# A change to a kernel

A Trainium2 kernel in Tile. Each change is traced through the code before it is run; then its result is given, and at the end why.

## The reference

~~~python
import numpy as np
import jax
import jax.numpy as jnp
def _softmax(x, axis=-1):
    return jax.nn.softmax(x, axis=axis)
def _gelu(x):
    return jax.nn.gelu(x, approximate=True)
def _silu(x):
    return jax.nn.silu(x)
def _sigmoid(x):
    return jax.nn.sigmoid(x)
def _layernorm(x, axis=-1, eps=1e-05):
    m = jnp.mean(x, axis=axis, keepdims=True)
    v = jnp.var(x, axis=axis, keepdims=True)
    return (x - m) / jnp.sqrt(v + eps)
def _scatter_add(tgt, idx, src, axis=0):
    return tgt.at[idx].add(src)
def _segment_sum(src, seg, n):
    return jax.ops.segment_sum(src, seg, n)
kernel_name = 'mk_sandwich_d1_jaxref_r8_e0248d'
def setup_inputs(seed: int=0):
    np.random.seed(seed)
    _w = jnp.asarray
    def _L0_attn_setup():
        import jax, jax.numpy as jnp
        import numpy as np
        B, T, C = (4, 512, 128)
        key = jax.random.key(seed)
        ks = jax.random.split(key, 6)
        s = 1.0 / np.sqrt(C)
        x = jax.random.normal(ks[0], (B, T, C), dtype=jnp.float32)
        Wi = jax.random.uniform(ks[1], (C, C), jnp.float32, -s, s)
        bi = jax.random.uniform(ks[2], (C,), jnp.float32, -s, s)
        Wr = jax.random.uniform(ks[3], (C, C), jnp.float32, -s, s)
        br = jax.random.uniform(ks[4], (C,), jnp.float32, -s, s)
        cap_lambda = jax.random.uniform(ks[5], (1,), jnp.float32, 0.9, 0.999)
        return {'x': x, 'Wi': Wi, 'bi': bi, 'Wr': Wr, 'br': br, 'cap_lambda': cap_lambda}
    _L0_attn_in = _L0_attn_setup()
    def _L0_ffn_setup():
        import jax, jax.numpy as jnp
        import numpy as np
        E = 32
        K = 4
        H = 128
        I = 96
        ROUTED_SCALING_FACTOR = 1.0
        key = jax.random.key(seed)
        k0, k1, k2, k3, k4, k5 = jax.random.split(key, 6)
        return {'hidden_states': jax.random.normal(k0, (1, 256, H), jnp.float32), 'gate_w': jax.random.normal(k1, (E, H), jnp.float32) * 0.02, 'w1': jax.random.normal(k2, (E, H, I), jnp.float32) * 0.02, 'w3': jax.random.normal(k3, (E, H, I), jnp.float32) * 0.02, 'w2': jax.random.normal(k4, (E, I, H), jnp.float32) * 0.02, 'e_bias': jax.random.normal(k5, (E,), jnp.float32) * 0.02}
    _L0_ffn_in = _L0_ffn_setup()
    _d = {'L0_attn_x': _L0_attn_in['x'], 'L0_attn_Wi': _L0_attn_in['Wi'], 'L0_attn_bi': _L0_attn_in['bi'], 'L0_attn_Wr': _L0_attn_in['Wr'], 'L0_attn_br': _L0_attn_in['br'], 'L0_attn_cap_lambda': _L0_attn_in['cap_lambda'], 'L0_ffn_gate_w': _L0_ffn_in['gate_w'], 'L0_ffn_w1': _L0_ffn_in['w1'], 'L0_ffn_w3': _L0_ffn_in['w3'], 'L0_ffn_w2': _L0_ffn_in['w2'], 'L0_ffn_e_bias': _L0_ffn_in['e_bias']}
    _x0 = _d['L0_attn_x']
    _d['L0_attn_x'] = jax.random.normal(jax.random.fold_in(jax.random.key(seed), 1), (16, 256, 128), dtype=_x0.dtype)
    del _x0
    return _d
def reference(L0_attn_x, L0_attn_Wi, L0_attn_bi, L0_attn_Wr, L0_attn_br, L0_attn_cap_lambda, L0_ffn_gate_w, L0_ffn_w1, L0_ffn_w3, L0_ffn_w2, L0_ffn_e_bias):
    def _L0_attn_ref(x, Wi, bi, Wr, br, cap_lambda):
        import jax, jax.numpy as jnp
        import numpy as np
        B, T, C = (4, 512, 128)
        it = jax.nn.sigmoid(jnp.einsum('btc,dc->btd', x, Wi) + bi)
        rt = jax.nn.sigmoid(jnp.einsum('btc,dc->btd', x, Wr) + br)
        at = jnp.exp(-8.0 * jax.nn.softplus(cap_lambda) * rt)
        gx = jnp.sqrt(1.0 - at ** 2) * (it * x)
        def step(h, inp):
            a, g = inp
            h = a * h + g
            return (h, h)
        _, ys = jax.lax.scan(step, jnp.zeros((x.shape[0], x.shape[2]), x.dtype), (jnp.swapaxes(at, 0, 1), jnp.swapaxes(gx, 0, 1)))
        return jnp.swapaxes(ys, 0, 1)
    def _L0_ffn_ref(hidden_states, gate_w, w1, w3, w2, e_bias):
        import jax, jax.numpy as jnp
        import numpy as np
        E = 32
        K = 4
        H = 128
        I = 96
        ROUTED_SCALING_FACTOR = 1.0
        orig_shape = hidden_states.shape
        x = hidden_states.reshape(-1, orig_shape[-1])
        T = x.shape[0]
        router_logits = x @ gate_w.T
        scores = jax.nn.sigmoid(router_logits.astype(jnp.float32))
        _, topk_ids = jax.lax.top_k(scores + e_bias[None, :], K)
        topk_w = jnp.take_along_axis(scores, topk_ids, axis=1)
        topk_w = topk_w / jnp.sum(topk_w, axis=1, keepdims=True)
        combine = jnp.zeros((T, E), jnp.float32).at[jnp.arange(T)[:, None], topk_ids].add(topk_w)
        g = jnp.einsum('th,ehi->tei', x, w1)
        u = jnp.einsum('th,ehi->tei', x, w3)
        a = jax.nn.silu(g) * u * combine[:, :, None].astype(x.dtype)
        out = jnp.einsum('tei,eih->th', a, w2)
        out = out * ROUTED_SCALING_FACTOR
        return out.reshape(orig_shape)
    x = L0_attn_x
    x = x + _layernorm(_L0_attn_ref(_layernorm(x, axis=-1), L0_attn_Wi, L0_attn_bi, L0_attn_Wr, L0_attn_br, L0_attn_cap_lambda), axis=-1)
    x = x + _layernorm(_L0_ffn_ref(_layernorm(x, axis=-1), L0_ffn_gate_w, L0_ffn_w1, L0_ffn_w3, L0_ffn_w2, L0_ffn_e_bias), axis=-1)
    return x
_drawn_inputs = setup_inputs
def setup_inputs(seed=0):
    import zlib
    import numpy as np
    out = dict(_drawn_inputs(seed))
    spreads = {}
    factors = {'L0_attn_br': 4.451}
    for name, (base, spread) in spreads.items():
        noise = np.random.default_rng([zlib.crc32(name.encode()), seed]).standard_normal(out[name].shape)
        drawn = base * np.exp(spread * noise) if base else spread * noise
        out[name] = jnp.asarray(drawn.astype(out[name].dtype))
    for name, factor in factors.items():
        out[name] = (out[name] * factor).astype(out[name].dtype)
    return out
~~~

## The kernel

This version passes the check below.

~~~python
from contextlib import ExitStack
import concourse.bass as bass
import concourse.tile as tile
from concourse import mybir
from concourse.masks import make_identity
from concourse._compat import with_exitstack
F32 = mybir.dt.float32
BF16 = mybir.dt.bfloat16
AF = mybir.ActivationFunctionType
ALU = mybir.AluOpType
AX = mybir.AxisListType
P = 128
EPS = 1e-5
TOPK = 4
LAG = 2
@with_exitstack
def tile_gated_scan_then_moe(
    ctx: ExitStack,
    tc: tile.TileContext,
    x: bass.AP,
    Wi: bass.AP,
    bi: bass.AP,
    Wr: bass.AP,
    br: bass.AP,
    cap_lambda: bass.AP,
    gate_w: bass.AP,
    w1: bass.AP,
    w3: bass.AP,
    w2: bass.AP,
    e_bias: bass.AP,
    out: bass.AP,
):
    nc = tc.nc
    B, T, C = x.shape
    E, H, I = w1.shape
    NB = E * I // P
    TPC = 4
    CH = TPC * P
    NCHUNK = B * T // CH
    SEQS = CH // T
    assert C == P and H == P and E * I % P == 0 and CH % T == 0 and 3 * E <= P
    x_rows = x.rearrange("b t c -> (b t) c").rearrange("(n p) c -> p n c", p=P)
    out_rows = out.rearrange("b t c -> (b t) c").rearrange("(n p) c -> p n c", p=P)
    const = ctx.enter_context(tc.tile_pool(name="const", bufs=1))
    work = ctx.enter_context(tc.tile_pool(name="work", bufs=2))
    small = ctx.enter_context(tc.tile_pool(name="small", bufs=3))
    hid = ctx.enter_context(tc.tile_pool(name="hid", bufs=4))
    ps_f = ctx.enter_context(tc.tile_pool(name="ps_f", bufs=5, space=bass.MemoryType.PSUM))
    ps_o = ctx.enter_context(tc.tile_pool(name="ps_o", bufs=1, space=bass.MemoryType.PSUM))
    ps_m = ctx.enter_context(tc.tile_pool(name="ps_m", bufs=2, space=bass.MemoryType.PSUM))
    def misc_psum(name, dtype=F32):
        return ps_m.tile([P, CH], dtype, tag="misc", name=name)
    x_all = const.tile([P, NCHUNK * TPC, C], F32, name="x_all")
    w1_sb = const.tile([P, E, I], F32, name="w1_sb")
    w3_sb = const.tile([P, E, I], F32, name="w3_sb")
    w2_sb = const.tile([P, NB, H], F32, name="w2_sb")
    wi_in = const.tile([P, C], F32, name="wi_in")
    wr_in = const.tile([P, C], F32, name="wr_in")
    gw_in = const.tile([E, H], F32, name="gw_in")
    bi_sb = const.tile([P, 1], F32, name="bi_sb")
    br_sb = const.tile([P, 1], F32, name="br_sb")
    cap = const.tile([P, 1], F32, name="cap")
    eb = const.tile([P, 1, E], F32, name="eb")
    def load_x(c):
        nc.sync.dma_start(
            out=x_all[:, c * TPC : (c + 1) * TPC, :],
            in_=x_rows[:, c * TPC : (c + 1) * TPC, :],
        )
    load_x(0)
    nc.scalar.dma_start(out=wi_in, in_=Wi)
    nc.scalar.dma_start(out=wr_in, in_=Wr)
    nc.scalar.dma_start(out=cap, in_=cap_lambda.partition_broadcast(P))
    nc.scalar.dma_start(out=bi_sb, in_=bi.rearrange("(p o) -> p o", o=1))
    nc.scalar.dma_start(out=br_sb, in_=br.rearrange("(p o) -> p o", o=1))
    nc.scalar.dma_start(out=gw_in, in_=gate_w)
    nc.scalar.dma_start(out=eb[:, 0, :], in_=e_bias.partition_broadcast(P))
    w2_rows = w2.rearrange("e i h -> (e i) h").rearrange("(k p) h -> p k h", p=P)
    PIECES = 4
    for s in range(PIECES):
        es = slice(s * E // PIECES, (s + 1) * E // PIECES)
        ks = slice(s * NB // PIECES, (s + 1) * NB // PIECES)
        nc.sync.dma_start(out=w1_sb[:, es, :], in_=w1[es].rearrange("e h i -> h e i"))
        nc.scalar.dma_start(out=w3_sb[:, es, :], in_=w3[es].rearrange("e h i -> h e i"))
        nc.sync.dma_start(out=w2_sb[:, ks, :], in_=w2_rows[:, ks, :])
    for c in range(1, NCHUNK):
        load_x(c)
    w1_f = w1_sb.rearrange("h e i -> h (e i)")
    w3_f = w3_sb.rearrange("h e i -> h (e i)")
    ident = const.tile([P, P], F32, name="ident")
    make_identity(nc, ident)
    ident_b = const.tile([P, P], BF16, name="ident_b")
    make_identity(nc, ident_b)
    eps_t = const.tile([P, 1], F32, name="eps_t")
    nc.gpsimd.memset(eps_t, EPS)
    carry = const.tile([P, TPC, E], F32, name="carry")
    nc.gpsimd.memset(carry, 1.0)
    nc.gpsimd.memset(carry[:, :, 0:1], 0.0)
    spread = const.tile([3 * E, NB * P], BF16, name="spread")
    nc.gpsimd.memset(spread[0:E, :], 1.0)
    nc.gpsimd.affine_select(
        out=spread[0:E, :], in_=spread[0:E, :], compare_op=ALU.is_ge, fill=0.0,
        base=0, pattern=[[1, NB * P]], channel_multiplier=-I,
    )
    nc.gpsimd.affine_select(
        out=spread[0:E, :], in_=spread[0:E, :], compare_op=ALU.is_ge, fill=0.0,
        base=I - 1, pattern=[[-1, NB * P]], channel_multiplier=I,
    )
    nc.gpsimd.tensor_copy(spread[E : 2 * E, :], spread[0:E, :])
    nc.gpsimd.tensor_copy(spread[2 * E : 3 * E, :], spread[0:E, :])
    wiT = const.tile([P, C], F32, name="wiT")
    wrT = const.tile([P, C], F32, name="wrT")
    gwT = const.tile([P, E], F32, name="gwT")
    for dst, src, rows in ((wiT, wi_in, P), (wrT, wr_in, P), (gwT, gw_in, E)):
        pt = misc_psum("wT_ps")
        nc.tensor.transpose(pt[:, :rows], src, ident[:rows, :rows])
        nc.scalar.copy(dst, pt[:, :rows])
    decay = const.tile([P, 1], F32, name="decay")
    nabs = const.tile([P, 1], F32, name="nabs")
    nc.vector.tensor_scalar(nabs, cap, -1.0, None, ALU.mult)
    nc.vector.tensor_tensor(nabs, nabs, cap, ALU.min)
    y = const.tile([P, 1], F32, name="y")
    nc.scalar.activation(y, nabs, AF.Exp)
    u = const.tile([P, 1], F32, name="u")
    nc.vector.tensor_scalar(u, y, 1.0, None, ALU.add)
    um1 = const.tile([P, 1], F32, name="um1")
    nc.vector.tensor_scalar(um1, u, 1.0, None, ALU.subtract)
    isz = const.tile([P, 1], F32, name="isz")
    nc.vector.tensor_scalar(isz, um1, 0.0, None, ALU.is_equal)
    lnu = const.tile([P, 1], F32, name="lnu")
    nc.scalar.activation(lnu, u, AF.Ln)
    nc.vector.tensor_tensor(lnu, lnu, isz, ALU.add)
    nc.vector.tensor_tensor(um1, um1, isz, ALU.add)
    nc.vector.reciprocal(um1, um1)
    nc.vector.tensor_tensor(y, y, um1, ALU.mult)
    nc.vector.tensor_tensor(y, y, lnu, ALU.mult)
    nc.vector.tensor_scalar(decay, cap, 0.0, None, ALU.max)
    nc.vector.tensor_tensor(decay, decay, y, ALU.add)
    nc.vector.tensor_scalar(decay, decay, -8.0, None, ALU.mult)
    def layernorm(dst, src, name):
        stats = small.tile([P, TPC, 6], F32, tag="stats", name=f"st_{name}")
        mv = small.tile([P, TPC, 2], F32, tag="mv", name=f"mv_{name}")
        for j in range(TPC):
            nc.vector.bn_stats(stats[:, j, :], src[:, j, :])
        for j in range(TPC):
            nc.vector.bn_aggr(mv[:, j, :], stats[:, j, :])
        rstd = small.tile([P, TPC], F32, tag="rstd", name=f"rs_{name}")
        nc.scalar.activation(rstd, mv[:, :, 1], AF.Sqrt, bias=eps_t)
        yield
        nc.vector.reciprocal(rstd, rstd)
        for j in range(TPC):
            nc.vector.tensor_scalar(
                dst[:, j, :], src[:, j, :], mv[:, j, 0:1], rstd[:, j : j + 1],
                ALU.subtract, ALU.mult,
            )
        yield
    def swap(dst, src, name):
        pt = misc_psum(f"sw_{name}")
        for j in range(TPC):
            nc.tensor.transpose(pt[:, j * P : (j + 1) * P], src[:, j, :], ident)
        nc.scalar.copy(dst, pt)
        yield
    def mix(c, got):
        xc = x_all[:, c * TPC : (c + 1) * TPC, :]
        xn = work.tile([P, TPC, C], F32, tag="xn", name=f"xn_{c}")
        yield from layernorm(xn, xc, f"a{c}")
        xnT = work.tile([P, CH], F32, tag="xnT", name=f"xnT_{c}")
        yield from swap(xnT, xn, f"a{c}")
        gates = []
        for wT, b_sb, n in ((wiT, bi_sb, "i"), (wrT, br_sb, "r")):
            pg = misc_psum(f"p{n}_{c}")
            nc.tensor.matmul(pg, lhsT=wT, rhs=xnT, start=True, stop=True)
            gate = work.tile([P, CH], F32, tag=f"g{n}", name=f"g{n}_{c}")
            nc.scalar.activation(gate, pg, AF.Sigmoid, bias=b_sb)
            gates.append(gate)
        it, rt = gates
        yield
        nc.gpsimd.tensor_tensor(it, it, xnT, ALU.mult)
        at = work.tile([P, CH], F32, tag="at", name=f"at_{c}")
        nc.scalar.activation(at, rt, AF.Exp, scale=decay)
        yield
        root = work.tile([P, CH], F32, tag="root", name=f"root_{c}")
        nc.vector.scalar_tensor_tensor(root, at, -1.0, at, ALU.mult, ALU.mult)
        nc.vector.tensor_scalar(root, root, 1.0, 0.0, ALU.add, ALU.max)
        nc.scalar.activation(root, root, AF.Sqrt)
        yield
        nc.gpsimd.tensor_tensor(root, root, it, ALU.mult)
        yield
        hs = work.tile([P, TPC, P], F32, tag="hs", name=f"hs_{c}")
        hs_f = hs.rearrange("d n t -> d (n t)")
        for s in range(SEQS):
            ss = slice(s * T, (s + 1) * T)
            nc.vector.tensor_tensor_scan(
                hs_f[:, ss], at[:, ss], root[:, ss], 0.0, ALU.mult, ALU.add
            )
        yield
        pt = misc_psum(f"back_{c}")
        for j in range(TPC):
            nc.tensor.transpose(pt[:, j * P : (j + 1) * P], hs[:, j, :], ident)
        x1 = work.tile([P, TPC, C], F32, tag="x1", name=f"x1_{c}", bufs=3)
        yield from layernorm(x1, pt.rearrange("p (n c) -> p n c", n=TPC), f"b{c}")
        nc.gpsimd.tensor_tensor(x1, x1, xc, ALU.add)
        yield
        hn = work.tile([P, TPC, C], F32, tag="xn", name=f"hn_{c}")
        yield from layernorm(hn, x1, f"c{c}")
        hT = work.tile([P, CH], F32, tag="hT", name=f"hT_{c}")
        yield from swap(hT, hn, f"c{c}")
        pl = misc_psum(f"pl_{c}")
        for j in range(TPC):
            nc.tensor.matmul(
                pl[:, j * E : (j + 1) * E], lhsT=hT[:, j * P : (j + 1) * P], rhs=gwT,
                start=True, stop=True,
            )
        scores = small.tile([P, TPC, E], F32, tag="scores", name=f"sc_{c}")
        nc.scalar.activation(scores.rearrange("p n e -> p (n e)"), pl[:, : TPC * E], AF.Sigmoid)
        yield
        sel = small.tile([P, TPC, E], F32, tag="sel", name=f"sel_{c}")
        nc.vector.tensor_tensor(sel, scores, eb.to_broadcast([P, TPC, E]), ALU.add)
        top = small.tile([P, TPC, 8], F32, tag="top", name=f"top_{c}")
        for j in range(TPC):
            nc.vector.max(top[:, j, :], sel[:, j, :])
        least = top[:, :, TOPK - 1 : TOPK].to_broadcast([P, TPC, E])
        chosen = small.tile([P, TPC, E], F32, tag="chosen", name=f"ch_{c}")
        nc.vector.tensor_tensor(chosen, sel, least, ALU.is_gt)
        tied = small.tile([P, TPC, E], F32, tag="tied", name=f"tied_{c}")
        nc.vector.tensor_tensor(tied, sel, least, ALU.is_equal)
        room = small.tile([P, TPC, 1], F32, tag="room", name=f"room_{c}")
        nc.vector.tensor_reduce(room[:, :, 0], chosen, AX.X, ALU.add)
        nc.vector.tensor_scalar(room, room, -1.0, float(TOPK), ALU.mult, ALU.add)
        rank = small.tile([P, TPC, E], F32, tag="rank", name=f"rank_{c}")
        nc.vector.tensor_tensor_scan(
            rank.rearrange("p n e -> p (n e)"), carry.rearrange("p n e -> p (n e)"),
            tied.rearrange("p n e -> p (n e)"), 0.0, ALU.mult, ALU.add,
        )
        nc.vector.tensor_tensor(rank, rank, room.to_broadcast([P, TPC, E]), ALU.is_le)
        nc.vector.tensor_tensor(tied, tied, rank, ALU.mult)
        nc.vector.tensor_tensor(chosen, chosen, tied, ALU.add)
        yield
        comb = small.tile([P, TPC, E], F32, tag="comb", name=f"comb_{c}")
        nc.vector.tensor_tensor(comb, chosen, scores, ALU.mult)
        total = small.tile([P, TPC, 1], F32, tag="total", name=f"tot_{c}")
        nc.vector.tensor_reduce(total[:, :, 0], comb, AX.X, ALU.add)
        nc.vector.reciprocal(total, total)
        nc.vector.tensor_tensor(comb, comb, total.to_broadcast([P, TPC, E]), ALU.mult)
        parts = small.tile([P, TPC, 3, E], BF16, tag="parts", name=f"parts_{c}")
        nc.vector.tensor_copy(parts[:, :, 0, :], comb)
        nc.vector.tensor_tensor(comb, comb, parts[:, :, 0, :], ALU.subtract)
        nc.vector.tensor_copy(parts[:, :, 1, :], comb)
        nc.vector.tensor_tensor(parts[:, :, 2, :], comb, parts[:, :, 1, :], ALU.subtract)
        yield
        pc = misc_psum(f"pc_{c}", BF16)
        for j in range(TPC):
            nc.tensor.transpose(
                pc[: 3 * E, j * P : (j + 1) * P],
                parts[:, j, :, :].rearrange("p s e -> p (s e)"), ident_b,
            )
        combT = work.tile([3 * E, CH], BF16, tag="combT", name=f"combT_{c}")
        nc.scalar.copy(combT, pc[: 3 * E, :])
        got[c] = (x1, hT, combT)
        yield
    def finish(c, acc, x1):
        ffT = work.tile([P, TPC, P], F32, tag="ffT", name=f"ffT_{c}")
        nc.scalar.copy(ffT.rearrange("h n t -> h (n t)"), acc)
        yield
        pt = misc_psum(f"ff_{c}")
        for j in range(TPC):
            nc.tensor.transpose(pt[:, j * P : (j + 1) * P], ffT[:, j, :], ident)
        res = work.tile([P, TPC, C], F32, tag="res", name=f"res_{c}")
        yield from layernorm(res, pt.rearrange("p (n c) -> p n c", n=TPC), f"d{c}")
        nc.gpsimd.tensor_tensor(res, res, x1, ALU.add)
        nc.sync.dma_start(out=out_rows[:, c * TPC : (c + 1) * TPC, :], in_=res)
        yield
    def experts(c, hT, combT, beside):
        acc = ps_o.tile([P, CH], F32, tag="acc", name=f"acc_{c}")
        acts = {}
        def down(k):
            nc.tensor.matmul(
                acc, lhsT=w2_sb[:, k, :], rhs=acts.pop(k), start=(k == 0), stop=(k == NB - 1)
            )
        for k in range(NB):
            ks = slice(k * P, (k + 1) * P)
            pg = ps_f.tile([P, CH], F32, tag="f", name=f"pg_{c}_{k}")
            nc.tensor.matmul(pg, lhsT=w1_f[:, ks], rhs=hT, start=True, stop=True)
            pu = ps_f.tile([P, CH], F32, tag="f", name=f"pu_{c}_{k}")
            nc.tensor.matmul(pu, lhsT=w3_f[:, ks], rhs=hT, start=True, stop=True)
            pw = ps_f.tile([P, CH], F32, tag="f", name=f"pw_{c}_{k}")
            nc.tensor.matmul(pw, lhsT=spread[:, ks], rhs=combT, start=True, stop=True)
            if k >= LAG:
                down(k - LAG)
            a = hid.tile([P, CH], F32, tag="a", name=f"a_{c}_{k}")
            nc.scalar.activation(a, pg, AF.Silu)
            nc.vector.tensor_tensor(a, a, pu, ALU.mult)
            nc.vector.tensor_tensor(a, a, pw, ALU.mult)
            acts[k] = a
            next(beside, None)
        for k in range(NB - LAG, NB):
            down(k)
        return acc
    def in_turn(*generators):
        for g in generators:
            yield from g
    ready = {}
    for _ in mix(0, ready):
        pass
    last = None
    for c in range(NCHUNK):
        x1, hT, combT = ready.pop(c)
        todo = [finish(*last)] if last else []
        if c + 1 < NCHUNK:
            todo.append(mix(c + 1, ready))
        beside = in_turn(*todo)
        acc = experts(c, hT, combT, beside)
        for _ in beside:
            pass
        last = (c, acc, x1)
    for _ in finish(*last):
        pass
_INS = [
    "L0_attn_x", "L0_attn_Wi", "L0_attn_bi", "L0_attn_Wr", "L0_attn_br", "L0_attn_cap_lambda",
    "L0_ffn_gate_w", "L0_ffn_w1", "L0_ffn_w3", "L0_ffn_w2", "L0_ffn_e_bias",
]
_OUTS = [((16, 256, 128), "float32")]
def kernel(**inputs):
    import numpy as _np
    import concourse.bacc as _bacc
    import concourse.tile as _tile
    from concourse import mybir as _mybir
    from concourse.bass_utils import run_bass_kernel_spmd as _run
    nc = _bacc.Bacc("TRN2", target_bir_lowering=False, num_devices=1)
    arrays, args = {}, []
    for name in _INS:
        a = _np.ascontiguousarray(inputs[name])
        arrays[f"in_{name}_dram"] = a
        args.append(nc.dram_tensor(f"in_{name}_dram", a.shape, _mybir.dt.from_np(a.dtype), kind="ExternalInput").ap())
    for i, (shape, dtype) in enumerate(_OUTS):
        dt = _mybir.dt.from_np(_np.dtype(dtype))
        args.append(nc.dram_tensor(f"out_{i}_dram", shape, dt, kind="ExternalOutput").ap())
    with _tile.TileContext(nc) as tc:
        tile_gated_scan_then_moe(tc, *args)
    r = _run(nc, [arrays], core_ids=[0])
    got = tuple(r.results[0][f"out_{i}_dram"] for i in range(len(_OUTS)))
    return got[0]
~~~

## The check

Each version is built for the chip and then run in the instruction-level simulator with its race detector on. The run must end, and the outputs must be finite and agree with the reference within bounds. A version can fail by a data race, a semaphore race, a deadlock, NaN or inf, wrong values, a read of memory that it has not written, or a refusal by the build. The simulator fills memory that was never written with NaN and refuses most reads of bytes that still belong to an earlier tile. Tile gives a tile its slot at its first write; tiles of one tag take their slots in the order in which the code first writes them, while other ready work may be reordered; a deadlock over slots is found when the kernel is built. The race detector takes semaphore waits and drains, with what follows from them, as order. Queue order serves between TensorE's matmuls and transposes, except in the row-tile case below; on another engine it does not order a compute instruction's write after an earlier compute instruction's read, whatever the distance. It also counts as data races, when nothing orders them, two engines on one PSUM bank and 32-partition quadrant, reads included; two matmuls from different row tiles of one tiling mode into one bank and quadrant; and two Pool instructions in which different Q7 cores both read or both write the same 16 partitions, the cores being counted from each operand's start partition. A wait on an engine's compute instruction covers its earlier compute instructions. Most reads of SBUF or PSUM bytes last written under another tensor's name are refused, padding included.

## Change 1, to the kernel above

~~~diff
--- before.py
+++ after.py
@@ -6,13 +6,17 @@
 from concourse._compat import with_exitstack
 F32 = mybir.dt.float32
 BF16 = mybir.dt.bfloat16
+I32 = mybir.dt.int32
+U32 = mybir.dt.uint32
 AF = mybir.ActivationFunctionType
 ALU = mybir.AluOpType
 AX = mybir.AxisListType
+ET = mybir.EngineType
 P = 128
 EPS = 1e-5
-TOPK = 4
-LAG = 2
+K = 4
+NGROUP = 2
+NOWHERE = 1.0e6
 @with_exitstack
 def tile_gated_scan_then_moe(
     ctx: ExitStack,
@@ -33,27 +37,41 @@
     nc = tc.nc
     B, T, C = x.shape
     E, H, I = w1.shape
-    NB = E * I // P
+    N = B * T
     TPC = 4
     CH = TPC * P
-    NCHUNK = B * T // CH
+    TG = N // NGROUP
+    NC = TG // CH
+    NT = TG // P
     SEQS = CH // T
-    assert C == P and H == P and E * I % P == 0 and CH % T == 0 and 3 * E <= P
+    NB = TG * K // P + E - 1
+    ST = TG + P
+    RW = H + K + 1
+    QB = 4
+    assert C == P and H == P and CH % T == 0
     x_rows = x.rearrange("b t c -> (b t) c").rearrange("(n p) c -> p n c", p=P)
     out_rows = out.rearrange("b t c -> (b t) c").rearrange("(n p) c -> p n c", p=P)
+    rows_in = [
+        nc.dram_tensor(f"rows_in_{g}", (E * ST + P, RW), F32, kind="Internal").ap()
+        for g in range(NGROUP)
+    ]
+    rows_out = [
+        nc.dram_tensor(f"rows_out_{g}", (K * TG, H), F32, kind="Internal").ap()
+        for g in range(NGROUP)
+    ]
     const = ctx.enter_context(tc.tile_pool(name="const", bufs=1))
     work = ctx.enter_context(tc.tile_pool(name="work", bufs=2))
     small = ctx.enter_context(tc.tile_pool(name="small", bufs=3))
-    hid = ctx.enter_context(tc.tile_pool(name="hid", bufs=4))
-    ps_f = ctx.enter_context(tc.tile_pool(name="ps_f", bufs=5, space=bass.MemoryType.PSUM))
-    ps_o = ctx.enter_context(tc.tile_pool(name="ps_o", bufs=1, space=bass.MemoryType.PSUM))
+    blk = ctx.enter_context(tc.tile_pool(name="blk", bufs=3))
     ps_m = ctx.enter_context(tc.tile_pool(name="ps_m", bufs=2, space=bass.MemoryType.PSUM))
+    ps_t = ctx.enter_context(tc.tile_pool(name="ps_t", bufs=2, space=bass.MemoryType.PSUM))
+    ps_g = ctx.enter_context(tc.tile_pool(name="ps_g", bufs=2, space=bass.MemoryType.PSUM))
+    ps_y = ctx.enter_context(tc.tile_pool(name="ps_y", bufs=2, space=bass.MemoryType.PSUM))
     def misc_psum(name, dtype=F32):
         return ps_m.tile([P, CH], dtype, tag="misc", name=name)
-    x_all = const.tile([P, NCHUNK * TPC, C], F32, name="x_all")
-    w1_sb = const.tile([P, E, I], F32, name="w1_sb")
-    w3_sb = const.tile([P, E, I], F32, name="w3_sb")
-    w2_sb = const.tile([P, NB, H], F32, name="w2_sb")
+    x_all = const.tile([P, N // P, C], F32, name="x_all")
+    w13 = const.tile([P, E + 1, 2 * I], F32, name="w13")
+    w2_sb = const.tile([I, E + 1, H], F32, name="w2_sb")
     wi_in = const.tile([P, C], F32, name="wi_in")
     wr_in = const.tile([P, C], F32, name="wr_in")
     gw_in = const.tile([E, H], F32, name="gw_in")
@@ -74,39 +92,49 @@
     nc.scalar.dma_start(out=br_sb, in_=br.rearrange("(p o) -> p o", o=1))
     nc.scalar.dma_start(out=gw_in, in_=gate_w)
     nc.scalar.dma_start(out=eb[:, 0, :], in_=e_bias.partition_broadcast(P))
-    w2_rows = w2.rearrange("e i h -> (e i) h").rearrange("(k p) h -> p k h", p=P)
+    for c in range(1, N // CH):
+        load_x(c)
     PIECES = 4
     for s in range(PIECES):
         es = slice(s * E // PIECES, (s + 1) * E // PIECES)
-        ks = slice(s * NB // PIECES, (s + 1) * NB // PIECES)
-        nc.sync.dma_start(out=w1_sb[:, es, :], in_=w1[es].rearrange("e h i -> h e i"))
-        nc.scalar.dma_start(out=w3_sb[:, es, :], in_=w3[es].rearrange("e h i -> h e i"))
-        nc.sync.dma_start(out=w2_sb[:, ks, :], in_=w2_rows[:, ks, :])
-    for c in range(1, NCHUNK):
-        load_x(c)
-    w1_f = w1_sb.rearrange("h e i -> h (e i)")
-    w3_f = w3_sb.rearrange("h e i -> h (e i)")
+        nc.sync.dma_start(out=w13[:, es, 0:I], in_=w1[es].rearrange("e h i -> h e i"))
+        nc.sync.dma_start(out=w13[:, es, I : 2 * I], in_=w3[es].rearrange("e h i -> h e i"))
+        nc.sync.dma_start(out=w2_sb[:, es, :], in_=w2[es].rearrange("e i h -> i e h"))
     ident = const.tile([P, P], F32, name="ident")
     make_identity(nc, ident)
-    ident_b = const.tile([P, P], BF16, name="ident_b")
-    make_identity(nc, ident_b)
     eps_t = const.tile([P, 1], F32, name="eps_t")
     nc.gpsimd.memset(eps_t, EPS)
-    carry = const.tile([P, TPC, E], F32, name="carry")
-    nc.gpsimd.memset(carry, 1.0)
-    nc.gpsimd.memset(carry[:, :, 0:1], 0.0)
-    spread = const.tile([3 * E, NB * P], BF16, name="spread")
-    nc.gpsimd.memset(spread[0:E, :], 1.0)
+    nc.gpsimd.memset(w13[:, E, :], 0.0)
+    nc.gpsimd.memset(w2_sb[:, E, :], 0.0)
+    ones = const.tile([P, P], BF16, name="ones")
+    nc.gpsimd.memset(ones, 1.0)
+    before = const.tile([P, P], BF16, name="before")
     nc.gpsimd.affine_select(
-        out=spread[0:E, :], in_=spread[0:E, :], compare_op=ALU.is_ge, fill=0.0,
-        base=0, pattern=[[1, NB * P]], channel_multiplier=-I,
+        out=before, in_=ones, compare_op=ALU.is_gt, fill=0.0,
+        base=0, pattern=[[1, P]], channel_multiplier=-1,
     )
-    nc.gpsimd.affine_select(
-        out=spread[0:E, :], in_=spread[0:E, :], compare_op=ALU.is_ge, fill=0.0,
-        base=I - 1, pattern=[[-1, NB * P]], channel_multiplier=I,
-    )
-    nc.gpsimd.tensor_copy(spread[E : 2 * E, :], spread[0:E, :])
-    nc.gpsimd.tensor_copy(spread[2 * E : 3 * E, :], spread[0:E, :])
+    def iota(name, parts, pattern, base=0, mult=0):
+        n = 1
+        for _, count in pattern:
+            n *= count
+        t = const.tile([parts, n], F32, name=name)
+        nc.gpsimd.iota(
+            t, pattern=pattern, base=base, channel_multiplier=mult,
+            allow_small_or_imprecise_dtypes=True,
+        )
+        return t
+    expert_of = iota("expert_of", P, [[1, E]])
+    room_of = iota("room_of", P, [[ST, E]])
+    kth = iota("kth", P, [[TG, K]])
+    token_of = iota("token_of", P, [[P, NT]], mult=1)
+    part_of = iota("part_of", P, [[0, 1]], mult=1)
+    block_of = iota("block_of", E, [[1, NB]])
+    slot_of = iota("slot_of", P, [[P, NB]], mult=1)
+    first_of = iota("first_of", E, [[P, NB]])
+    own_room = iota("own_room", E, [[0, 1]], mult=ST)
+    unused = iota("unused", P, [[0, 1]], base=E * ST, mult=1)
+    zeros = const.tile([P, RW], F32, name="zeros")
+    nc.gpsimd.memset(zeros, 0.0)
     wiT = const.tile([P, C], F32, name="wiT")
     wrT = const.tile([P, C], F32, name="wrT")
     gwT = const.tile([P, E], F32, name="gwT")
@@ -159,7 +187,22 @@
             nc.tensor.transpose(pt[:, j * P : (j + 1) * P], src[:, j, :], ident)
         nc.scalar.copy(dst, pt)
         yield
-    def mix(c, got):
+    filled = [const.tile([P, E], F32, name=f"filled_{g}") for g in range(NGROUP)]
+    share = [const.tile([P, NT, K], F32, name=f"share_{g}") for g in range(NGROUP)]
+    sent = [[] for _ in range(NGROUP)]
+    back = [[] for _ in range(NGROUP)]
+    for g in range(NGROUP):
+        nc.gpsimd.tensor_copy(filled[g], room_of)
+        sent[g].append(nc.sync.dma_start(out=rows_in[g][E * ST :, :], in_=zeros))
+    def after(ins, others):
+        for o in others:
+            tc.add_manual_dep(
+                ins.ins, o.ins.name,
+                mybir.DependencyInfo(mybir.DependencyClass.Sync, mybir.DependencyReason.DATA),
+                reason="rows in DRAM",
+            )
+    def mix(g, cg):
+        c = g * NC + cg
         xc = x_all[:, c * TPC : (c + 1) * TPC, :]
         xn = work.tile([P, TPC, C], F32, tag="xn", name=f"xn_{c}")
         yield from layernorm(xn, xc, f"a{c}")
@@ -174,7 +217,7 @@
             gates.append(gate)
         it, rt = gates
         yield
-        nc.gpsimd.tensor_tensor(it, it, xnT, ALU.mult)
+        nc.vector.tensor_tensor(it, it, xnT, ALU.mult)
         at = work.tile([P, CH], F32, tag="at", name=f"at_{c}")
         nc.scalar.activation(at, rt, AF.Exp, scale=decay)
         yield
@@ -183,8 +226,7 @@
         nc.vector.tensor_scalar(root, root, 1.0, 0.0, ALU.add, ALU.max)
         nc.scalar.activation(root, root, AF.Sqrt)
         yield
-        nc.gpsimd.tensor_tensor(root, root, it, ALU.mult)
-        yield
+        nc.vector.tensor_tensor(root, root, it, ALU.mult)
         hs = work.tile([P, TPC, P], F32, tag="hs", name=f"hs_{c}")
         hs_f = hs.rearrange("d n t -> d (n t)")
         for s in range(SEQS):
@@ -196,12 +238,13 @@
         pt = misc_psum(f"back_{c}")
         for j in range(TPC):
             nc.tensor.transpose(pt[:, j * P : (j + 1) * P], hs[:, j, :], ident)
-        x1 = work.tile([P, TPC, C], F32, tag="x1", name=f"x1_{c}", bufs=3)
-        yield from layernorm(x1, pt.rearrange("p (n c) -> p n c", n=TPC), f"b{c}")
-        nc.gpsimd.tensor_tensor(x1, x1, xc, ALU.add)
-        yield
-        hn = work.tile([P, TPC, C], F32, tag="xn", name=f"hn_{c}")
-        yield from layernorm(hn, x1, f"c{c}")
+        h1 = work.tile([P, TPC, C], F32, tag="xn", name=f"h1_{c}")
+        yield from layernorm(h1, pt.rearrange("p (n c) -> p n c", n=TPC), f"b{c}")
+        nc.vector.tensor_tensor(xc, xc, h1, ALU.add)
+        yield
+        row = work.tile([P, TPC, RW], F32, tag="row", name=f"row_{c}")
+        hn = row[:, :, 0:H]
+        yield from layernorm(hn, xc, f"c{c}")
         hT = work.tile([P, CH], F32, tag="hT", name=f"hT_{c}")
         yield from swap(hT, hn, f"c{c}")
         pl = misc_psum(f"pl_{c}")
@@ -216,104 +259,248 @@
         sel = small.tile([P, TPC, E], F32, tag="sel", name=f"sel_{c}")
         nc.vector.tensor_tensor(sel, scores, eb.to_broadcast([P, TPC, E]), ALU.add)
         top = small.tile([P, TPC, 8], F32, tag="top", name=f"top_{c}")
+        which = small.tile([P, TPC, 8], U32, tag="which", name=f"which_{c}")
         for j in range(TPC):
             nc.vector.max(top[:, j, :], sel[:, j, :])
-        least = top[:, :, TOPK - 1 : TOPK].to_broadcast([P, TPC, E])
-        chosen = small.tile([P, TPC, E], F32, tag="chosen", name=f"ch_{c}")
-        nc.vector.tensor_tensor(chosen, sel, least, ALU.is_gt)
-        tied = small.tile([P, TPC, E], F32, tag="tied", name=f"tied_{c}")
-        nc.vector.tensor_tensor(tied, sel, least, ALU.is_equal)
-        room = small.tile([P, TPC, 1], F32, tag="room", name=f"room_{c}")
-        nc.vector.tensor_reduce(room[:, :, 0], chosen, AX.X, ALU.add)
-        nc.vector.tensor_scalar(room, room, -1.0, float(TOPK), ALU.mult, ALU.add)
-        rank = small.tile([P, TPC, E], F32, tag="rank", name=f"rank_{c}")
-        nc.vector.tensor_tensor_scan(
-            rank.rearrange("p n e -> p (n e)"), carry.rearrange("p n e -> p (n e)"),
-            tied.rearrange("p n e -> p (n e)"), 0.0, ALU.mult, ALU.add,
-        )
-        nc.vector.tensor_tensor(rank, rank, room.to_broadcast([P, TPC, E]), ALU.is_le)
-        nc.vector.tensor_tensor(tied, tied, rank, ALU.mult)
-        nc.vector.tensor_tensor(chosen, chosen, tied, ALU.add)
-        yield
-        comb = small.tile([P, TPC, E], F32, tag="comb", name=f"comb_{c}")
-        nc.vector.tensor_tensor(comb, chosen, scores, ALU.mult)
+        for j in range(TPC):
+            nc.vector.max_index(which[:, j, :], top[:, j, :], sel[:, j, :])
+        hot = work.tile([P, TPC, K, E], F32, tag="hot", name=f"hot_{c}")
+        nc.vector.tensor_tensor(
+            hot,
+            expert_of.unsqueeze(1).unsqueeze(1).to_broadcast([P, TPC, K, E]),
+            which[:, :, 0:K].unsqueeze(3).to_broadcast([P, TPC, K, E]),
+            ALU.is_equal,
+        )
+        chose = small.tile([P, TPC, E], BF16, tag="chose", name=f"chose_{c}")
+        with nc.allow_low_precision("counts of at most one"):
+            nc.vector.tensor_reduce(chose, hot.rearrange("p j k e -> p j e k"), AX.X, ALU.add)
+        yield
+        pr = misc_psum(f"rank_{c}")
+        rank = pr[:, : (TPC + 1) * E].rearrange("p (j e) -> p j e", e=E)
+        nc.tensor.matmul(rank[:, 0:TPC, :], lhsT=before, rhs=chose, start=True, stop=False,
+                         skip_group_check=True)
+        for j in range(TPC - 1):
+            nc.tensor.matmul(
+                rank[:, j + 1 : TPC, :], lhsT=ones,
+                rhs=chose[:, j : j + 1, :].to_broadcast([P, TPC - 1 - j, E]),
+                start=False, stop=False, skip_group_check=True,
+            )
+        for j in range(TPC):
+            nc.tensor.matmul(rank[:, TPC, :], lhsT=ones, rhs=chose[:, j, :],
+                             start=False, stop=(j == TPC - 1), skip_group_check=True)
+        place = small.tile([P, TPC, E], F32, tag="place", name=f"place_{c}")
+        nc.vector.tensor_tensor(
+            place, rank[:, 0:TPC, :], filled[g].unsqueeze(1).to_broadcast([P, TPC, E]), ALU.add
+        )
+        nc.vector.tensor_tensor(filled[g], filled[g], rank[:, TPC, :], ALU.add)
+        yield
+        prod = work.tile([P, TPC, K, E], F32, tag="prod", name=f"prod_{c}")
+        nc.vector.tensor_tensor(
+            prod, hot, place.unsqueeze(2).to_broadcast([P, TPC, K, E]), ALU.mult
+        )
+        nc.vector.tensor_reduce(row[:, :, H : H + K], prod, AX.X, ALU.add)
+        nc.vector.tensor_copy(
+            row[:, :, H + K : RW], token_of[:, cg * TPC : (cg + 1) * TPC].unsqueeze(2)
+        )
+        rows = small.tile([P, TPC, K], I32, tag="rows", name=f"rows_{c}")
+        nc.vector.tensor_copy(rows, row[:, :, H : H + K])
+        for j in range(TPC):
+            for k in range(K):
+                sent[g].append(
+                    nc.gpsimd.indirect_dma_start(
+                        out=rows_in[g],
+                        out_offset=bass.IndirectOffsetOnAxis(ap=rows[:, j, k : k + 1], axis=0),
+                        in_=row[:, j, :], in_offset=None,
+                        bounds_check=E * ST - 1, oob_is_err=False,
+                    )
+                )
+        yield
+        wk = small.tile([P, TPC, K], F32, tag="wk", name=f"wk_{c}")
+        nc.vector.tensor_tensor(
+            prod, hot, scores.unsqueeze(2).to_broadcast([P, TPC, K, E]), ALU.mult
+        )
+        nc.vector.tensor_reduce(wk, prod, AX.X, ALU.add)
         total = small.tile([P, TPC, 1], F32, tag="total", name=f"tot_{c}")
-        nc.vector.tensor_reduce(total[:, :, 0], comb, AX.X, ALU.add)
+        nc.vector.tensor_reduce(total[:, :, 0], wk, AX.X, ALU.add)
         nc.vector.reciprocal(total, total)
-        nc.vector.tensor_tensor(comb, comb, total.to_broadcast([P, TPC, E]), ALU.mult)
-        parts = small.tile([P, TPC, 3, E], BF16, tag="parts", name=f"parts_{c}")
-        nc.vector.tensor_copy(parts[:, :, 0, :], comb)
-        nc.vector.tensor_tensor(comb, comb, parts[:, :, 0, :], ALU.subtract)
-        nc.vector.tensor_copy(parts[:, :, 1, :], comb)
-        nc.vector.tensor_tensor(parts[:, :, 2, :], comb, parts[:, :, 1, :], ALU.subtract)
-        yield
-        pc = misc_psum(f"pc_{c}", BF16)
-        for j in range(TPC):
-            nc.tensor.transpose(
-                pc[: 3 * E, j * P : (j + 1) * P],
-                parts[:, j, :, :].rearrange("p s e -> p (s e)"), ident_b,
-            )
-        combT = work.tile([3 * E, CH], BF16, tag="combT", name=f"combT_{c}")
-        nc.scalar.copy(combT, pc[: 3 * E, :])
-        got[c] = (x1, hT, combT)
-        yield
-    def finish(c, acc, x1):
-        ffT = work.tile([P, TPC, P], F32, tag="ffT", name=f"ffT_{c}")
-        nc.scalar.copy(ffT.rearrange("h n t -> h (n t)"), acc)
-        yield
-        pt = misc_psum(f"ff_{c}")
-        for j in range(TPC):
-            nc.tensor.transpose(pt[:, j * P : (j + 1) * P], ffT[:, j, :], ident)
+        nc.vector.tensor_tensor(
+            share[g][:, cg * TPC : (cg + 1) * TPC, :], wk, total.to_broadcast([P, TPC, K]),
+            ALU.mult,
+        )
+        yield
+    def table(g):
+        ends = const.tile([1, E], I32, name=f"ends_{g}")
+        nc.vector.tensor_copy(ends, filled[g][0:1, :])
+        for e in range(0, E, 4):
+            _, rs = nc.values_load_multi_w_load_instructions(
+                ends[0:1, e : e + 4], engines={ET.SP}, min_val=0, max_val=E * ST - P,
+                skip_runtime_bounds_check_because="an expert has at most ST - 128 rows",
+            )
+            for r in rs:
+                sent[g].append(nc.sync.dma_start(out=rows_in[g][bass.ds(r, P), :], in_=zeros))
+        pt = misc_psum(f"cnt_{g}")
+        nc.tensor.transpose(pt[:E, :P], filled[g], ident)
+        n = small.tile([E, 1], F32, tag="n", name=f"n_{g}")
+        nc.vector.tensor_tensor(n, pt[:E, 0:1], own_room, ALU.subtract)
+        ni = small.tile([E, 1], I32, tag="ni", name=f"ni_{g}")
+        nc.vector.tensor_scalar(ni, n, float(P - 1), None, ALU.add)
+        nc.vector.tensor_scalar(ni, ni, 7, None, ALU.arith_shift_right)
+        blocks = small.tile([E, 1], F32, tag="blocks", name=f"blocks_{g}")
+        nc.vector.tensor_copy(blocks, ni)
+        blocks_b = small.tile([E, 1], BF16, tag="blocks_b", name=f"blocks_b_{g}")
+        nc.vector.tensor_copy(blocks_b, ni)
+        pb = misc_psum(f"first_{g}")
+        nc.tensor.matmul(pb[:E, 0:1], lhsT=before[:E, :E], rhs=blocks_b, start=True, stop=True)
+        first = small.tile([E, 1], F32, tag="first", name=f"first_{g}")
+        nc.vector.tensor_copy(first, pb[:E, 0:1])
+        last = small.tile([E, 1], F32, tag="last", name=f"last_{g}")
+        nc.vector.tensor_tensor(last, first, blocks, ALU.add)
+        past = small.tile([E, 1], F32, tag="past", name=f"past_{g}")
+        nc.vector.scalar_tensor_tensor(past, first, float(P), n, ALU.mult, ALU.add)
+        parts = small.tile([E, 3, NB], BF16, tag="parts", name=f"parts_{g}", bufs=1)
+        nc.vector.tensor_scalar(parts[:, 0, :], block_of, last, None, ALU.is_ge)
+        nc.vector.tensor_scalar(parts[:, 1, :], block_of, last, blocks, ALU.is_ge, ALU.mult)
+        live = small.tile([E, NB], F32, tag="live", name=f"live_{g}", bufs=1)
+        nc.vector.tensor_scalar(live, first_of, past, -1.0, ALU.subtract, ALU.mult)
+        nc.vector.tensor_scalar(live, live, float(P), 0.0, ALU.min, ALU.max)
+        nc.vector.scalar_tensor_tensor(
+            parts[:, 2, :], block_of, first, live, ALU.is_ge, ALU.mult
+        )
+        ps = misc_psum(f"list_{g}")
+        nc.tensor.matmul(
+            ps[:, : 3 * NB], lhsT=ones[:E, :], rhs=parts.rearrange("e s i -> e (s i)"),
+            start=True, stop=True,
+        )
+        whose, skip, used = (ps[:, s * NB : (s + 1) * NB] for s in range(3))
+        own = const.tile([P, NB], F32, name=f"own_{g}")
+        nc.vector.scalar_tensor_tensor(own, whose, float(ST), slot_of, ALU.mult, ALU.add)
+        nc.vector.scalar_tensor_tensor(own, skip, -float(P), own, ALU.mult, ALU.add)
+        nc.vector.tensor_scalar(own, own, unused, None, ALU.min)
+        real = const.tile([P, NB], I32, name=f"real_{g}")
+        nc.vector.tensor_scalar(real, used, part_of, None, ALU.is_gt)
+        where = const.tile([P, NB], I32, name=f"where_{g}")
+        nc.vector.tensor_copy(where[0:1, :], own[0:1, :])
+        expert = const.tile([P, NB], I32, name=f"expert_{g}")
+        nc.vector.tensor_copy(expert[0:1, :], whose[0:1, :])
+        return own, real, where, expert
+    def experts(g, own, real, where, expert):
+        for q in range(0, NB, QB):
+            nb = min(QB, NB - q)
+            n_ = f"{g}_{q}"
+            xb = blk.tile([P, QB, RW], F32, tag="xb", name=f"xb_{n_}", bufs=4)
+            _, rs = nc.values_load_multi_w_load_instructions(
+                where[0:1, q : q + nb], engines={ET.SP}, min_val=0, max_val=E * ST,
+                skip_runtime_bounds_check_because="a block starts within the table",
+            )
+            for b, r in enumerate(rs):
+                ld = nc.sync.dma_start(out=xb[:, b, :], in_=rows_in[g][bass.ds(r, P), :])
+                after(ld, sent[g])
+            hit = small.tile([P, QB, K], F32, tag="hit", name=f"hit_{n_}")
+            nc.vector.tensor_tensor(
+                hit[:, :nb, :], xb[:, :nb, H : H + K],
+                own[:, q : q + nb].unsqueeze(2).to_broadcast([P, nb, K]), ALU.is_equal,
+            )
+            nc.vector.tensor_tensor(
+                hit[:, :nb, :], hit[:, :nb, :],
+                kth.unsqueeze(1).to_broadcast([P, nb, K]), ALU.mult,
+            )
+            dest = small.tile([P, QB], F32, tag="dest", name=f"dest_{n_}")
+            nc.vector.tensor_reduce(dest[:, :nb], hit[:, :nb, :], AX.X, ALU.add)
+            nc.vector.tensor_tensor(dest[:, :nb], dest[:, :nb], xb[:, :nb, RW - 1], ALU.add)
+            goal = small.tile([P, QB], F32, tag="goal", name=f"goal_{n_}")
+            nc.gpsimd.memset(goal, NOWHERE)
+            nc.vector.copy_predicated(goal[:, :nb], real[:, q : q + nb], dest[:, :nb])
+            goal_i = small.tile([P, QB], I32, tag="goal_i", name=f"goal_i_{n_}", bufs=4)
+            nc.vector.tensor_copy(goal_i[:, :nb], goal[:, :nb])
+            pt = ps_t.tile([P, QB * P], F32, tag="t", name=f"xT_ps_{n_}")
+            for b in range(nb):
+                nc.tensor.transpose(pt[:, b * P : (b + 1) * P], xb[:, b, 0:H], ident)
+            xT = blk.tile([P, QB * P], F32, tag="xT", name=f"xT_{n_}")
+            nc.scalar.copy(xT[:, : nb * P], pt[:, : nb * P])
+            act = blk.tile([P, QB, I], F32, tag="act", name=f"act_{n_}")
+            _, es = nc.values_load_multi_w_load_instructions(
+                expert[0:1, q : q + nb], engines={ET.PE}, min_val=0, max_val=E,
+                skip_runtime_bounds_check_because="an expert's number, or E",
+            )
+            for h in range(0, nb, 2):
+                m = min(2, nb - h)
+                pg = ps_g.tile([P, 2, 2 * I], F32, tag="g", name=f"gu_{n_}_{h}")
+                for b in range(m):
+                    nc.tensor.matmul(
+                        pg[:, b, :], lhsT=xT[:, (h + b) * P : (h + b + 1) * P],
+                        rhs=w13[:, bass.ds(es[h + b], 1), :].rearrange("h o i -> h (o i)"),
+                        start=True, stop=True,
+                    )
+                nc.scalar.activation(act[:, h : h + m, :], pg[:, :m, 0:I], AF.Silu)
+                nc.vector.tensor_tensor(
+                    act[:, h : h + m, :], act[:, h : h + m, :], pg[:, :m, I : 2 * I], ALU.mult
+                )
+            pa = ps_t.tile([P, QB * P], F32, tag="t", name=f"aT_ps_{n_}")
+            for b in range(nb):
+                nc.tensor.transpose(pa[:I, b * P : (b + 1) * P], act[:, b, :], ident)
+            aT = blk.tile([I, QB * P], F32, tag="aT", name=f"aT_{n_}")
+            nc.scalar.copy(aT[:, : nb * P], pa[:I, : nb * P])
+            py = ps_y.tile([P, QB, H], F32, tag="y", name=f"y_ps_{n_}")
+            for b in range(nb):
+                nc.tensor.matmul(
+                    py[:, b, :], lhsT=aT[:, b * P : (b + 1) * P],
+                    rhs=w2_sb[:, bass.ds(es[b], 1), :].rearrange("i o h -> i (o h)"),
+                    start=True, stop=True,
+                )
+            yb = blk.tile([P, QB, H], F32, tag="yb", name=f"yb_{n_}", bufs=4)
+            nc.vector.tensor_copy(yb[:, :nb, :], py[:, :nb, :])
+            for b in range(nb):
+                back[g].append(
+                    nc.gpsimd.indirect_dma_start(
+                        out=rows_out[g],
+                        out_offset=bass.IndirectOffsetOnAxis(ap=goal_i[:, b : b + 1], axis=0),
+                        in_=yb[:, b, :], in_offset=None,
+                        bounds_check=K * TG - 1, oob_is_err=False,
+                    )
+                )
+            yield
+    def combine(g, cg):
+        c = g * NC + cg
+        xc = x_all[:, c * TPC : (c + 1) * TPC, :]
+        yk = work.tile([P, TPC, K, H], F32, tag="yk", name=f"yk_{c}")
+        view = rows_out[g].rearrange("(k n p) h -> p k n h", k=K, p=P)
+        for k in range(K):
+            eng = nc.sync if k % 2 else nc.scalar
+            ld = eng.dma_start(out=yk[:, :, k, :], in_=view[:, k, cg * TPC : (cg + 1) * TPC, :])
+            after(ld, back[g])
+        yield
+        ff = work.tile([P, TPC, H], F32, tag="ff", name=f"ff_{c}")
+        for j in range(TPC):
+            w = share[g][:, cg * TPC + j, :]
+            nc.vector.tensor_scalar(ff[:, j, :], yk[:, j, 0, :], w[:, 0:1], None, ALU.mult)
+            for k in range(1, K):
+                nc.vector.scalar_tensor_tensor(
+                    ff[:, j, :], yk[:, j, k, :], w[:, k : k + 1], ff[:, j, :],
+                    ALU.mult, ALU.add,
+                )
+        yield
         res = work.tile([P, TPC, C], F32, tag="res", name=f"res_{c}")
-        yield from layernorm(res, pt.rearrange("p (n c) -> p n c", n=TPC), f"d{c}")
-        nc.gpsimd.tensor_tensor(res, res, x1, ALU.add)
+        yield from layernorm(res, ff, f"d{c}")
+        nc.gpsimd.tensor_tensor(res, res, xc, ALU.add)
         nc.sync.dma_start(out=out_rows[:, c * TPC : (c + 1) * TPC, :], in_=res)
         yield
-    def experts(c, hT, combT, beside):
-        acc = ps_o.tile([P, CH], F32, tag="acc", name=f"acc_{c}")
-        acts = {}
-        def down(k):
-            nc.tensor.matmul(
-                acc, lhsT=w2_sb[:, k, :], rhs=acts.pop(k), start=(k == 0), stop=(k == NB - 1)
-            )
-        for k in range(NB):
-            ks = slice(k * P, (k + 1) * P)
-            pg = ps_f.tile([P, CH], F32, tag="f", name=f"pg_{c}_{k}")
-            nc.tensor.matmul(pg, lhsT=w1_f[:, ks], rhs=hT, start=True, stop=True)
-            pu = ps_f.tile([P, CH], F32, tag="f", name=f"pu_{c}_{k}")
-            nc.tensor.matmul(pu, lhsT=w3_f[:, ks], rhs=hT, start=True, stop=True)
-            pw = ps_f.tile([P, CH], F32, tag="f", name=f"pw_{c}_{k}")
-            nc.tensor.matmul(pw, lhsT=spread[:, ks], rhs=combT, start=True, stop=True)
-            if k >= LAG:
-                down(k - LAG)
-            a = hid.tile([P, CH], F32, tag="a", name=f"a_{c}_{k}")
-            nc.scalar.activation(a, pg, AF.Silu)
-            nc.vector.tensor_tensor(a, a, pu, ALU.mult)
-            nc.vector.tensor_tensor(a, a, pw, ALU.mult)
-            acts[k] = a
-            next(beside, None)
-        for k in range(NB - LAG, NB):
-            down(k)
-        return acc
     def in_turn(*generators):
         for g in generators:
             yield from g
-    ready = {}
-    for _ in mix(0, ready):
-        pass
-    last = None
-    for c in range(NCHUNK):
-        x1, hT, combT = ready.pop(c)
-        todo = [finish(*last)] if last else []
-        if c + 1 < NCHUNK:
-            todo.append(mix(c + 1, ready))
-        beside = in_turn(*todo)
-        acc = experts(c, hT, combT, beside)
+    def run(main, beside=iter(()), each=1):
+        for _ in main:
+            for _ in range(each):
+                next(beside, None)
         for _ in beside:
             pass
-        last = (c, acc, x1)
-    for _ in finish(*last):
-        pass
+    run(in_turn(*(mix(0, cg) for cg in range(NC))))
+    for g in range(NGROUP):
+        blocks = table(g)
+        todo = [combine(g - 1, cg) for cg in range(NC)] if g else []
+        if g + 1 < NGROUP:
+            todo += [mix(g + 1, cg) for cg in range(NC)]
+        run(experts(g, *blocks), in_turn(*todo), each=3)
+    run(in_turn(*(combine(NGROUP - 1, cg) for cg in range(NC))))
 _INS = [
     "L0_attn_x", "L0_attn_Wi", "L0_attn_bi", "L0_attn_Wr", "L0_attn_br", "L0_attn_cap_lambda",
     "L0_ffn_gate_w", "L0_ffn_w1", "L0_ffn_w3", "L0_ffn_w2", "L0_ffn_e_bias",
~~~

### Trace

1. The hunks in order.
- Constants: `K = 4`, `NGROUP = 2`, `NOWHERE`, and the types I32 and U32. `LAG` and `TOPK` go.
- Shapes: N=4096, TG=2048, NC=4, NT=16, SEQS=2, NB=64+31=95, ST=2176, RW=133. DRAM gains `rows_in_g` (69760 rows) and `rows_out_g` (8192 rows).
- Pools: `hid`, `ps_f`, `ps_o` go; `blk`, `ps_t`, `ps_g`, `ps_y` come.
- Weights: `w13` [128,33,192] and `w2_sb` [96,33,128], with a 33rd expert set to zero.
- Constants: `ones`, `before`, the iotas, `zeros`.
- `mix`: adds x in place, scatters each token to four rows. `table` lists blocks. `experts` computes blocks through registers. `combine` gathers and finishes.

2. Space. PSUM: four pools of 2 bufs, one tag each, make 8 banks. The widest tiles are 2048 B; `gu` is 2×192×4=1536 B. It fits exactly. SBUF: x_all 16384, w13 25344, w2_sb 16896 and small constants give about 68 KB. `work` has about thirteen tiles near 2 KB and `yk` of 8 KB, twice, near 70 KB. `blk` is about 34 KB. With `small` the sum is near 180 KB, well below 208 KiB.

3. Do the iota tiles share a slot, since each is made as `t` in one function of a `bufs=1` pool? Each carries its own `name=`. The original code gives an explicit `tag` wherever names vary per chunk but slots must rotate, which implies that a given name separates tiles. The exact default rule is not printed; no failure follows from the lines.

4. Rank in PSUM. `before[k,m]` is 1 where m-k>0, so the first matmul gives each token the number of earlier tokens in its own tile. It has start=True, clears the bank's bits and sets columns 0..127. Trips j=0,1,2 add to tiles 1..3, 2..3 and 3. The fifth area, columns 128..159, first meets start=False at j=0. Its bits are clear, so it is overwritten and then added to three times. That is the idiom the Trainium skill's PSUM page gives: `first_mm` only on the first matmul in the bank, disjoint columns. `skip_group_check=True` accompanies all of them. The data is correct.

5. `place = rank + filled[g]`, then `filled[g]` gains the totals. `filled` starts at e·2176 on every partition. Each of the four experts of a token is distinct: `max` takes eight values and `max_index` their positions. `hot` is one-hot per k, `prod` summed over E is the row number, at most 69503, exact in fp32. So all scattered rows of one group are distinct, within one DMA and between DMAs.
Operand shapes: `hot` has three free dims, with `which` at steps 8,1,0. The Trainium skill gives `s3s3d3_tt` three 3-D patterns, into which the three free dims go. The reduction to BF16 stands under `allow_low_precision`, and its values are 0 or 1.

6. Who fills the rows that a block reads? A live block of expert e starts below the end of e's rows and runs 128 rows. `table` writes `zeros` at rows [end, end+128), with end = `filled[g][0, e]`. The maximum is 31·2176+2048=69504 = E·ST-P, exactly `max_val`. A block ends at most at end+127, so every row is written. The zero rows never meet token rows, nor the next expert's room, because ST=TG+128. The last 128 rows are written before `mix`. Writes to `rows_in` are disjoint in bytes, so no write pair needs an order.

7. Is each load ordered after its writes? `after(ld, sent[g])` names every scatter (4·16=64), the spare-room write and 32 tail writes, as Sync dependencies. `sent[1]` holds all its scatters before `table(1)`, because `run` drains `beside`. Likewise `combine(g-1)` starts after `experts(g-1)` has filled `back[g-1]`. Two DMAs have no order of their own when one reads what the other wrote, but these are completion waits. The source tiles `row`, `rows`, `yb` and `goal_i` are pool tiles, tracked on reuse.

8. Block arithmetic by hand. `n` is the transposed `filled` minus e·ST, and `(n+127)>>7` gives blocks; the second instruction is int32 in and out. With n=300: 3 blocks. At most 8192/128+31=95 blocks in all, equal to NB. `first` is the exclusive sum through `before[:E,:E]`.
For block i of expert e, `whose` counts experts with last ≤ i, which is e, and an expert without blocks is counted past. `skip` is first_e. Thus own = e·2176 + 128(i-first)+p. `live` is 128·first+n-128i clipped to 0..128: 128,128,44 for n=300. Masked by i ≥ first, only one expert contributes. BF16 holds every entry exactly (at most 128).
For i past the total, whose=32 and own is clipped to 69632+p, so the block reads zero rows and uses expert 32, both written.

9. Could the shift misread its constant? It is the Python integer `7` on an int32 tensor, a bit operation. The Trainium skill says an immediate there is a raw pattern; how the builder encodes it is not printed. The integer form is the natural one; this stays a small residual.

10. Blocks q=0, 48, 92: nb = 4, 4, 3. At q=92 `h` is 0 then 2 with m=2, 1. Every read of `xb`, `pt`, `xT`, `act`, `pa`, `py` is cut to `nb` or `m`. `hit` picks the one k whose stored place equals `own`, so dest=k·2048+token. Padding rows have `real`=0, keep 1e6 in `goal`, and the scatter's bound of 8191 drops them. Each (k, token) goes out once, so all 8192 rows of `rows_out` are written and none twice.

11. Matmul operands: `w13[:, ds(e,1), :]` is [128,192], the output 192 columns in one bank; `aT` [96,128] with `w2_sb` [96,128]. The transpose gives `pa[:96, 128]`. Silu reads `pg` on ScalarE, then VectorE reads the other half; tile tracking serialises the bank. Each VectorE instruction takes only one tensor from PSUM: `whose` with `slot_of`, `act` with `pg`, `rank` with `filled`. GpSimd touches no PSUM.

12. `combine` views row k·2048+n·128+p, which agrees with `token_of`=128n+p in the group. `share` is indexed the same way. `xc` holds the sum after the first layer through `tensor_tensor(xc, xc, h1)`, so the final add is the right residual.

13. Slots: tag `xn` holds `xn` and then `h1`, two bufs in order. In `mix`, misc tiles are evacuated in turn. `xb` with four bufs is freed by VectorE and the transposes of the same block. No wait leads back to a later first write. Registers are 4 per load, many loads in a row; their allocation is outside the printed lines.

14. Weighing. No fault is found. The riskiest new access is the register-addressed read of `rows_in`, closed by `after(ld, sent[g])` and the tail writes of `zeros`. What remains open is builder conduct (the shift's constant, register pressure) and how the detector sees the indirect scatters. A pass is forecast.

Verdict before the run: it passes the check (chance of passing: 73 in 100).

### Result

The version passed the check. It also gave the right result on a Trainium2 chip.

## Why change 1 passed

A near version produced NaN or inf:

~~~text
NonfiniteError: rows_in_0 has 16492 nan elements, 96.875%
~~~

From that version to this one (the hunks that bear on the fault; 2 others are left out):

~~~diff
--- before.py
+++ after.py
@@ -46,4 +46,5 @@
     SEQS = CH // T
     NB = TG * K // P + E - 1
+    ST = TG + P
     RW = H + K + 1
     QB = 4
@@ -52,5 +53,5 @@
     out_rows = out.rearrange("b t c -> (b t) c").rearrange("(n p) c -> p n c", p=P)
     rows_in = [
-        nc.dram_tensor(f"rows_in_{g}", (E * TG + E * P, RW), F32, kind="Internal").ap()
+        nc.dram_tensor(f"rows_in_{g}", (E * ST + P, RW), F32, kind="Internal").ap()
         for g in range(NGROUP)
     ]
@@ -124,5 +125,5 @@
         return t
     expert_of = iota("expert_of", P, [[1, E]])
-    room_of = iota("room_of", P, [[TG, E]])
+    room_of = iota("room_of", P, [[ST, E]])
     kth = iota("kth", P, [[TG, K]])
     token_of = iota("token_of", P, [[P, NT]], mult=1)
@@ -131,5 +132,8 @@
     slot_of = iota("slot_of", P, [[P, NB]], mult=1)
     first_of = iota("first_of", E, [[P, NB]])
-    own_room = iota("own_room", E, [[0, 1]], mult=TG)
+    own_room = iota("own_room", E, [[0, 1]], mult=ST)
+    unused = iota("unused", P, [[0, 1]], base=E * ST, mult=1)
+    zeros = const.tile([P, RW], F32, name="zeros")
+    nc.gpsimd.memset(zeros, 0.0)
     wiT = const.tile([P, C], F32, name="wiT")
     wrT = const.tile([P, C], F32, name="wrT")
@@ -190,4 +194,5 @@
     for g in range(NGROUP):
         nc.gpsimd.tensor_copy(filled[g], room_of)
+        sent[g].append(nc.sync.dma_start(out=rows_in[g][E * ST :, :], in_=zeros))
     def after(ins, others):
         for o in others:
@@ -307,5 +312,5 @@
                         out_offset=bass.IndirectOffsetOnAxis(ap=rows[:, j, k : k + 1], axis=0),
                         in_=row[:, j, :], in_offset=None,
-                        bounds_check=E * TG - 1, oob_is_err=False,
+                        bounds_check=E * ST - 1, oob_is_err=False,
                     )
                 )
@@ -325,4 +330,13 @@
         yield
     def table(g):
+        ends = const.tile([1, E], I32, name=f"ends_{g}")
+        nc.vector.tensor_copy(ends, filled[g][0:1, :])
+        for e in range(0, E, 4):
+            _, rs = nc.values_load_multi_w_load_instructions(
+                ends[0:1, e : e + 4], engines={ET.SP}, min_val=0, max_val=E * ST - P,
+                skip_runtime_bounds_check_because="an expert has at most ST - 128 rows",
+            )
+            for r in rs:
+                sent[g].append(nc.sync.dma_start(out=rows_in[g][bass.ds(r, P), :], in_=zeros))
         pt = misc_psum(f"cnt_{g}")
         nc.tensor.transpose(pt[:E, :P], filled[g], ident)
@@ -360,6 +374,7 @@
         whose, skip, used = (ps[:, s * NB : (s + 1) * NB] for s in range(3))
         own = const.tile([P, NB], F32, name=f"own_{g}")
-        nc.vector.scalar_tensor_tensor(own, whose, float(TG), slot_of, ALU.mult, ALU.add)
+        nc.vector.scalar_tensor_tensor(own, whose, float(ST), slot_of, ALU.mult, ALU.add)
         nc.vector.scalar_tensor_tensor(own, skip, -float(P), own, ALU.mult, ALU.add)
+        nc.vector.tensor_scalar(own, own, unused, None, ALU.min)
         real = const.tile([P, NB], I32, name=f"real_{g}")
         nc.vector.tensor_scalar(real, used, part_of, None, ALU.is_gt)
~~~

The easiest break is a block load that reaches rows no token filled. `ld = nc.sync.dma_start(out=xb[:, b, :], in_=rows_in[g][bass.ds(r, P), :])` always takes 128 rows, while an expert's count is rarely a multiple of 128.

The near version scattered tokens but had no filler rows. Its message fits one such load exactly: 128·133 = 17024 elements, 96.875% is 31/32, and 16492 = 124·133. So 124 rows were unwritten and 4 were written, likely a block holding only 4 tokens. The message names `rows_in_0` but not the instruction.

Here `table` writes `zeros` over the 128 rows from each expert's end. The last live block starts at or before end-1, so it reaches at most end+126. `ST = TG + P` keeps the tail inside the expert's own room even at 2048 tokens: 67456+2048+128 = 69632. Blocks past the list are held at `E * ST` by `unused` and `ALU.min`, where 128 zero rows are written. `after(ld, sent[g])` orders each load behind 64 scatters, 32 tails and the spare write.

The rule is the check's: unwritten memory holds NaN, and the run must stay finite.

The trace in hindsight. The forecast was right. Step 6 decided it, with steps 7 and 8: the tail rows, the spare rows, the room `ST` and the clip to the spare rows are what separates the two versions in the printed hunks; `after` stands unchanged in both, and only the list `sent[g]` grows by the new writes. Step 13 is false in "Registers are 4 per load": the `experts` load at q=92 takes 3, since 95-92 = 3. Step 3 rested on a guess about names as tags, step 9 on the encoding of the integer `7`, and step 13 on unprinted register allocation. The pass and the right chip result settle those three for this kernel, as well as the detector's view of the indirect scatters that step 14 left open.

To carry over. When a dense loop becomes fixed-size blocks read from a scattered DRAM table, check that each block's padding rows and each unused block are written, lie in their own room, and are ordered before the load.
